# A change to a kernel

A Trainium2 kernel in raw Bass. Each change is traced through the code before it is run; then its result is given, and at the end why.

## The inputs

From the reference program:

~~~python
kernel_name = 'mk_audio_tower_d1_tok_audfeat256_c0a4a2'
~~~

The reference program's inputs, by name, type and shape:

~~~text
x: float32 [128, 1000, 16]
L0_tok_W: float32 [256, 256]
L0_tok_b: float32 [256]
L0_tok_gamma: float32 [256]
L0_tok_beta: float32 [256]
L0_attn_Wq: float32 [256, 256]
L0_attn_bq: float32 [256]
L0_attn_Wk: float32 [256, 256]
L0_attn_bk: float32 [256]
L0_attn_Wv: float32 [256, 256]
L0_attn_bv: float32 [256]
L0_attn_scale: float32 [1]
L0_ffn_router_w1: float32 [256, 128]
L0_ffn_router_b1: float32 [128]
L0_ffn_router_w2: float32 [128, 6]
L0_ffn_router_b2: float32 [6]
L0_ffn_expert_w1: float32 [6, 256, 256]
L0_ffn_expert_b1: float32 [6, 256]
L0_ffn_expert_w2: float32 [6, 256, 256]
L0_ffn_expert_b2: float32 [6, 256]
L0_ffn_expert_w3: float32 [6, 256, 256]
L0_ffn_expert_b3: float32 [6, 256]
~~~

## The kernel

This version passes the check below. Parts that the changes do not touch are left out, as marked.

~~~python
from collections import namedtuple
from contextlib import ExitStack
import numpy as np
import concourse.bass as bass
from concourse import mybir
F32 = mybir.dt.float32
F32R = mybir.dt.float32r
BF16 = mybir.dt.bfloat16
I32 = mybir.dt.int32
U32 = mybir.dt.uint32
ALU = mybir.AluOpType
ACT = mybir.ActivationFunctionType
AX_X = mybir.AxisListType.X
P = 128
BATCH, SEQ, FEAT = 128, 1000, 16
PATCH, STRIDE = 16, 8
TOK = (SEQ - PATCH) // STRIDE + 1
ROWS_X = SEQ * FEAT // P
D = 256
DC = D // P
NE, TOPK = 6, 2
E8 = 8
EPS = 1e-5
GB = 4
G = BATCH // GB
GT = GB * TOK
NTOK = BATCH * TOK
DEPTH = 5
RING = 3
SENT = 4
KEPT = 4
# ... lines 32 to 41 left out
EARLY = 6
DECIDE = 19
NCHUNK = NE * 3 * DC
# ... lines 45 to 51 stand in the diff
YO = 4
TAILS = 8
ROW, EXPERT, NEW_W, NEW_SMALL, ADD_AT, COLS = range(6)
# ... lines 55 to 60 left out
DRAIN = G + 1
# ... lines 62 to 72 left out
def wait(eng, sem, value):
    if value <= 0:
        return
    eng.wait_ge(sem, value)
def wait_apart(eng, sem, value, passed):
    eng.wait_ge(sem, value)
    eng.sem_inc(passed, 1)
def audio_tower(nc, x, tok_w, tok_b, tok_gamma, tok_beta, wq, bq, wk, bk, wv, bv, scale,
                rw1, rb1, rw2, rb2, eweights, esmall, out):
    with ExitStack() as ctx:
        def sb(name, shape, dt=F32):
            return ctx.enter_context(nc.sbuf_tensor(name, shape, dt))
        def sem(name):
            return ctx.enter_context(nc.semaphore(name))
        banks = [ctx.enter_context(nc.psum_tensor(f"bank{i}", [P, 512], F32)) for i in range(8)]
        rows_dram = nc.dram_tensor("expert_rows", [NE * REGION + SPARE * TILE, REC], F32, kind="Internal").ap()
        split_dram = nc.dram_tensor("split_weights", [NCHUNK, P, 2 * D], F32, kind="Internal").ap()
        tab_dram = nc.dram_tensor("tile_table", [NT, COLS], I32, kind="Internal").ap()
        half_dram = nc.dram_tensor("half_table", [NH, HCOLS], I32, kind="Internal").ap()
        ident = sb("ident", [P, P])
# ... lines 93 to 99 stand in the diff
        gamma_bc, beta_bc = sb("gamma_bc", [P, D]), sb("beta_bc", [P, D])
        bq_col, bk_col, score_col = (sb(n, [P, DC]) for n in ("bq_col", "bk_col", "score_col"))
        key_sum, shift_col, key_bias, rest_col = (sb(n, [P, DC]) for n in ("key_sum", "shift_col", "key_bias", "rest_col"))
# ... lines 103 to 109 left out
        h = sb("h", [P, KEPT, GB, D])
        rec = sb("rec", [P, SENT, GB, REC])
        stats = sb("stats", [P, 3, GB, 6])
        mv = sb("mv", [P, 3, GB, 2])
        square = sb("square", [P, D])
        tok_mean, bias_mean = sb("tok_mean", [P, DC]), sb("bias_mean", [P, 1])
        vareps = sb("vareps", [P, 3, GB])
        rstd = sb("rstd", [P, 3, GB])
        nmr = sb("nmr", [P, 2, GB])
# ... lines 119 to 165 left out
        with ExitStack() as part_a:
            def sba(name, shape, dt=F32):
# ... lines 168 to 174 stand in the diff
            y = sba("y", [P, GB, D])
            xn1 = sba("xn1", [P, GB, D])
            xn1T_hi, xn1T_lo = sba("xn1T_hi", [P, DC, GT], F32R), sba("xn1T_lo", [P, DC, GT], F32R)
            xn1T = sba("xn1T", [P, 2, DC, GT])
            qT = sba("qT", [P, DC, GT])
            v_sb = sba("v_sb", [P, GB, D])
            probs = sba("probs", [P, GB, TOK + 1])
            pT = sba("pT", [P, GB * TOK])
            xn2T = sba("xn2T", [P, DC, GT])
            rhT = sba("rhT", [P, GT])
# ... lines 185 to 190 left out
        yo = sb("yo", [P, YO, TB, D])
        gsel = sb("gsel", [P, TB, E8])
        gcol = sb("gcol", [P, YO, TB])
        S = {n: sem(n) for n in (
            "tok_loaded", "tok_bias_loaded", "const_loaded", "centred", "squares", "pool_const", "dve_const", "invs", "proj_high", "proj_low", "bias_zero",
            "w_high", "w_low", "dummy_cleared", "xT_high", "xT_low", "xn1T_low", "tok_ps", "ln1", "rstd13", "rstd2", "xn1_ready", "xn1T_ps", "xn1T_sb",
            "fold_ps", "fold_sb", "folded", "bv_ready", "bv_placed", "q_ps", "q_sb", "v_ps", "v_ready", "scores_ps", "score_max", "probs_ready", "pT_ps", "pT_sb",
            "av_ps", "av", "xn2_ready", "xn2T_ps", "xn2T_sb", "rh_ps", "rh_sb", "logits_ps", "topk", "gate_exp",
            "pos_ps", "pos", "early", "table", "pads_written", "tab_kept", "tab_loaded",
            "txT_ps", "tx_act", "tx_lo", "h1_ps", "h1_v", "h1_split", "h2_ps", "h2_v", "h2_split",
            "tail_kept", "y_ps", "y_dve", "y_gated", "dve_passed", "pool_passed", "sp_passed",
# ... lines 202 to 204 left out
        h2_stored = [sem(f"h2_stored{i}") for i in range(KEPT)]
        scattered = [sem(f"scattered{i}") for i in range(SENT)]
        raw_loaded = [sem(f"raw_loaded{i}") for i in range(RING)]
        w_stored = [sem(f"w_stored{i}") for i in range(RING)]
        rows_loaded = [sem(f"rows_loaded{i}") for i in range(SLOTS)]
# ... lines 210 to 216 stand in the diff
                return ()
            if it < FIRST_CHUNKS:
# ... lines 219 to 221 left out
        def deviations(it):
            return 2 * (it + 2)
        def uses(slot, ring):
            return (G - slot + ring - 1) // ring
        def pipeline(step):
            def straight(it):
                def group_of(s):
                    g = it - s
                    return (g, g % RING, g // RING) if 0 <= g < G else None
# ... lines 231 to 235 left out
        def bank_read(eng, *uses):
            for s, g, count in uses:
                if 0 <= g < G:
                    eng.wait_ge(s, count)
                    return
# ... lines 241 to 282 left out
        def _(sp):
            def const(dst, src):
                sp.dma_start(dst, src).then_inc(S["const_loaded"], 16)
            def load_x(g):
                wait(sp, S["xT_low"], g - RING + 1)
                sp.dma_start(x_in[:, g % RING, :], x[:, bass.ds(g * (GB * ROWS_X), GB * ROWS_X)]
                             ).then_inc(x_loaded[g % RING], 16)
            def load_chunk(n):
                wait(sp, S["w_low"], n - RING + 1)
                sp.dma_start(raw_w[:, n % RING, :], eweights[bass.ds(n, 1), :, :].rearrange("o p n -> (o p) n")
# ... lines 293 to 301 stand in the diff
            const(rw2_sb[:], rw2)
            const(rb2_bc[:], rb2.to_broadcast([P, NE]))
# ... lines 304 to 306 left out
            def spare_rows(i):
                if i < 2:
                    sp.dma_start(out[NTOK + i * TILE:NTOK + (i + 1) * TILE, :].rearrange("(p j) n -> p j n", p=P),
                                 pad_rows[:, :, 0:D]).then_inc(S["dummy_cleared"], 16)
                else:
                    at = NE * REGION + (i - 2) * TILE
                    src = pad_rows[:] if i % 2 == 0 else xg[:, 0, :, :]
                    sp.dma_start(rows_dram[at:at + TILE, :].rearrange("(p j) n -> p (j n)", p=P),
                                 src.rearrange("p j n -> p (j n)")).then_inc(S["dummy_cleared"], 16)
            load_x(1)
            def step(it, group_of):
# ... lines 318 to 326 left out
                for n in chunks_of(it):
                    sp.wait_ge(S["w_high"], n + 1)
                    sp.wait_ge(S["w_low"], n + 1)
# ... lines 330 to 334 left out
                if group_of(2):
                    g, slot, rnd = group_of(2)
                    sp.wait_ge(S["av"], g * AV_N + 1 + GB)
# ... lines 338 to 344 stand in the diff
                    early_rows(it - (DRAIN - 7))
                if DRAIN - 5 <= it < DRAIN - 5 + WSLOTS:
# ... lines 347 to 480 left out
                sp.wait_ge(y_added[i], (NT - i + 1) // 2 * ADDED)
            sp.wait_ge(S["half_added"], NH * HALF_ADDED)
# ... lines 483 to 496 stand in the diff
                               pattern=[[-1, P]], channel_multiplier=1).then_inc(done, 1)
            pool.iota(iota8[:], [[1, E8]], base=0, channel_multiplier=0,
                      allow_small_or_imprecise_dtypes=True).then_inc(done, 1)
            pool.iota(tokid[:], [[TOK, GB]], base=0, channel_multiplier=1,
                      allow_small_or_imprecise_dtypes=True).then_inc(done, 1)
            pool.iota(place[:, RING - 1, GB, :], [[REGION, E8]], base=0, channel_multiplier=0,
                      allow_small_or_imprecise_dtypes=True).then_inc(done, 1)
            pool.iota(t_iota[:], [[-1, SLOTS + 1]], base=-EARLY, channel_multiplier=1,
                      allow_small_or_imprecise_dtypes=True).then_inc(done, 1)
            pool.iota(t_base[:], [[REGION, E8]], base=0, channel_multiplier=0,
                      allow_small_or_imprecise_dtypes=True).then_inc(done, 1)
            pool.iota(t_pair[:], [[0, 1]], base=-1, channel_multiplier=1).then_inc(done, 1)
            pool.memset(t_zero[:], 0.0).then_inc(done, 1)
# ... lines 510 to 516 stand in the diff
                      channel_multiplier=TB).then_inc(done, 1)
            pool.memset(picked[:], 0.0).then_inc(done, 1)
            def inverse_std(norms, ready, n):
                count = len(range(NORMS)[norms])
                pool.tensor_scalar(vareps[0:TOK, norms, :], mv[0:TOK, norms, :, 1], EPS, None, ALU.add).then_inc(ready, 1)
                pool.wait_ge(ready, n * 2 + 1)
                pool.tensor_tensor(rstd[0:TOK, norms, :], vareps[0:TOK, norms, :],
                                   neghalf[0:TOK, :].unsqueeze(1).to_broadcast([TOK, count, GB]), ALU.pow
# ... lines 525 to 531 left out
                        rec[0:TOK, slot, j, :], None).then_inc(scattered[slot], 16)
            def step(it, group_of):
                xa, x0, x2, x4, x5 = (group_of(s) for s in (-1, 0, 2, 4, 5))
# ... lines 535 to 541 stand in the diff
                if xa:
                    g, slot, rnd = xa
                    wait_apart(pool, S["squares"], (g + 1) * GB, S["pool_passed"])
                if x2:
                    g, slot, rnd = x2
                    wait(pool, S["xn2_ready"], g * GB)
                    wait_apart(pool, S["av"], g * AV_N + 1 + 3 * GB, S["pool_passed"])
                if xa or x2:
                    inverse_std(slice(0, NORMS, 2) if xa and x2 else slice(0, 1) if xa else slice(2, NORMS),
                                S["rstd13"], it + 1)
                if x4:
                    g, slot, rnd = x4
                    pool.wait_ge(S["pos"], (g + 1) * POS_N)
# ... lines 555 to 578 left out
            def add_half(t):
# ... lines 580 to 582 left out
                wait_apart(pool, y_added[0], even, S["pool_passed"])
                wait_apart(pool, y_added[1], odd, S["pool_passed"])
                add_rows(t, S["half_added"])
            def add_rows(t, landing):
                wait_apart(pool, S["y_gated"], gated_up_to(t.q + 1), S["pool_passed"])
# ... lines 588 to 591 left out
            for t in ORDER:
                if t.half:
                    add_half(t)
                else:
# ... lines 596 to 602 stand in the diff
                return mm
            one = ones_r[:].bitcast(F32)
            def fold_weights():
                pe.wait_ge(S["const_loaded"], N_CONST)
# ... lines 607 to 618 left out
                for c in range(DC):
                    mm = pe.matmul(banks[2][0:1, 0:D], one[:, 0:1], proj_raw["v"][:, c, :],
                                   start=(c == 0), stop=(c == DC - 1))
                mm.then_inc(S["fold_ps"], 1)
            def fold_rest():
# ... lines 624 to 628 left out
                for c in range(DC):
                    mm = pe.matmul(banks[3][:, DC:DC + 1], one, rest_col[:, c:c + 1], start=(c == 0), stop=(c == DC - 1))
                mm.then_inc(S["fold_ps"], 1)
            def step(it, group_of):
                xa, x1, x2, x3, x4 = (group_of(s) for s in (-1, 1, 2, 3, 4))
                if it == 1:
                    pe.wait_ge(S["bv_ready"], 1)
                if x1:
                    g, slot, rnd = x1
                    for c in range(DC):
                        bank_read(pe, (S["av"], it - 3, (it - 3) * AV_N + 3 + 2 * c), (S["q_sb"], it - 2, (it - 2) * 2 + 2))
                        for j in range(GB):
                            pe.wait_ge(S["xn1_ready"], g * GB + j + 1)
                            mm = pe.transpose(banks[1 + c][:, j * TOK:(j + 1) * TOK],
                                              xn1[0:TOK, j, c * P:(c + 1) * P], ident[0:TOK, 0:TOK])
                        mm.then_inc(S["xn1T_ps"], 1)
                if x2:
                    g, slot, rnd = x2
                    pe.wait_ge(S["q_sb"], g * 2 + 2)
                    bank_read(pe, (S["rh_sb"], it - 4, it - 3), (S["probs_ready"], it - 3, (it - 3) * GB + GB))
                    for j in range(GB):
                        for c in range(DC):
                            mm = pe.matmul(banks[5][0:TOK, j * TOK:(j + 1) * TOK], qT[:, c, j * TOK:(j + 1) * TOK],
                                           xn1T[:, g % 2, c, j * TOK:(j + 1) * TOK], start=(c == 0), stop=(c == DC - 1))
                    mm.then_inc(S["scores_ps"], 1)
                if it == DRAIN - 2:
                    pe.wait_ge(S["ln1"], (G - 1) * LN1_N + 2)
                    turn(ORDER[0], 6)
                if it == DRAIN - 1:
                    first_layer(ORDER[0], 6)
                if it == DRAIN:
                    second_layer(ORDER[0], 6, S["h1_v"], 1)
                if it == DRAIN + 1:
                    first_layer(ORDER[1], 6)
                if it == DRAIN + 2:
                    second_layer(ORDER[1], 4, S["rh_sb"], G - 1)
                if it == 0:
                    fold_weights()
                if xa:
                    g, slot, rnd = xa
                    pe.wait_ge(S["xT_high"], g + 1)
                    pe.wait_ge(S["xT_low"], g + 1)
                    if it == -1:
                        pe.wait_ge(S["proj_low"], 1)
                    for pair in range(2):
                        bank_read(pe, (S["ln1"], g - 1, (g - 1) * LN1_N + 1 + pair))
                        for j in (0, 1):
# ... lines 676 to 686 stand in the diff
                if x3:
                    g, slot, rnd = x3
                    for c in range(DC):
                        if c == 0:
                            bank_read(pe, (S["v_ready"], it - 2, (it - 2) * 2 + 2), (S["pos"], it - 5, (it - 5) * POS_N + 1))
                        else:
                            bank_read(pe, (S["v_ready"], it - 2, (it - 2) * 2 + 1), (S["pT_sb"], it - 3, it - 2))
                        for j in range(GB):
                            pe.wait_ge(S["xn2_ready"], g * GB + j + 1)
                            mm = pe.transpose(banks[3 + c][:, j * TOK:(j + 1) * TOK],
# ... lines 697 to 703 stand in the diff
                    pe.wait_ge(S["xn1T_low"], g * 2 + 2)
                    bank_read(pe, (S["topk"], it - 4, (it - 4) * TOPK_N + 1), (S["q_sb"], it - 2, (it - 2) * 2 + 1))
                    for m in range(DC):
                        for c in range(DC):
                            mm = product(banks[m][:, 0:GT], [proj["q"][:, b, c, m * P:(m + 1) * P] for b in range(2)],
                                         [xn1T_hi[:, c, :], xn1T_lo[:, c, :]], c == 0, c == DC - 1)
                        mm.then_inc(S["q_ps"], 1)
                if x4:
                    g, slot, rnd = x4
                    pe.wait_ge(S["topk"], g * TOPK_N + 17)
                    bank_read(pe, (S["xn2T_sb"], it - 3, (it - 3) * 2 + 1), (S["pos"], it - 5, (it - 5) * POS_N + 1))
                    W = (GB + 1) * E8
                    pe.matmul(banks[3][0:TOK, 0:W], before[0:TOK, 0:TOK], picked[0:TOK, :], start=True, stop=False,
                              skip_group_check=True)
                    for k in range(1, GB + 1):
                        mm = pe.matmul(banks[3][0:TOK, k * E8:W], ones[0:TOK, 0:TOK], picked[0:TOK, 0:W - k * E8],
                                       start=False, stop=(k == GB), skip_group_check=True)
                    mm.then_inc(S["pos_ps"], 1)
                if x2:
                    g, slot, rnd = x2
                    bank_read(pe, (S["xn2T_sb"], it - 3, (it - 3) * 2 + 2), (S["v_ready"], it - 2, (it - 2) * 2 + 1))
                    for j in range(GB):
                        pe.wait_ge(S["probs_ready"], g * GB + j + 1)
                        mm = pe.transpose(banks[4][0:TOK + 1, j * TOK:(j + 1) * TOK], probs[0:TOK, j, :],
                                          ident[0:TOK, 0:TOK])
                    mm.then_inc(S["pT_ps"], 1)
                if x3:
# ... lines 731 to 733 left out
                    for c in range(DC):
                        mm = pe.matmul(banks[5][:, 0:GT], rw1_sb[:, c, :], xn2T[:, c, :],
                                       start=(c == 0), stop=(c == DC - 1))
                    mm.then_inc(S["rh_ps"], 1)
                if x2:
# ... lines 739 to 743 left out
                    for pair in range(2):
                        bank_read(pe, ((S["q_sb"], it - 1, (it - 1) * 2 + 2), (S["xn1T_sb"], it - 1, (it - 1) * 4 + 2))[pair],
                                  (S["av"], it - 3, (it - 3) * AV_N + 3 + 2 * pair))
                        for j in (0, 1):
                            b = 2 * pair + j
                            mm = pe.matmul(banks[1 + pair][0:TOK, j * D:(j + 1) * D], pT[0:TOK + 1, b * TOK:(b + 1) * TOK],
                                           v_sb[0:TOK + 1, b, :], start=True, stop=True)
                        mm.then_inc(S["av_ps"], 1)
                if x3:
# ... lines 753 to 755 left out
                    for j in range(GB):
                        mm = pe.matmul(banks[0][0:TOK, j * E8:j * E8 + NE], rhT[:, j * TOK:(j + 1) * TOK], rw2_sb[:],
# ... lines 758 to 767 left out
                if x1:
# ... lines 769 to 771 left out
                    for pair in range(2):
# ... lines 773 to 777 left out
                        for j in (0, 1):
                            b = 2 * pair + j
                            into = banks[4 - pair][0:TOK, j * D:(j + 1) * D]
                            for c in range(DC):
                                mm = product(into, [t[:, c, b * TOK:(b + 1) * TOK] for t in (xn1T_hi, xn1T_lo)],
                                             [proj["v"][:, b2, c, :] for b2 in range(2)], c == 0, c == DC - 1)
                        mm.then_inc(S["v_ps"], 1)
            def turn(t, at):
                rows_here(pe, t)
                for c in range(DC):
                    if at == 0:
                        pe.wait_ge(S["tx_act"], t.q * 4 - 3 + c)
                    for j in range(t.blocks):
                        mm = pe.transpose(banks[at + c][:, j * P:(j + 1) * P], rows_in(t)[:, j, c * P:(c + 1) * P],
                                          ident[:])
                    mm.then_inc(S["txT_ps"], 1)
            def layer(t, n, bank, hi, lo, read, count, done):
                w, cols = weights_in(t), t.blocks * P
                for m in range(DC):
                    wait(pe, read, count + m)
                    for c in range(DC):
                        for p, (wh, act) in enumerate(((0, hi), (0, lo), (1, hi))):
                            mm = pe.matmul(banks[bank + m][:, 0:cols], w[:, n, c, wh, m * P:(m + 1) * P], act[:, c, 0:cols],
# ... lines 801 to 811 left out
            def third_layer(t):
# ... lines 813 to 815 left out
                for b in range(2):
# ... lines 817 to 820 left out
                    for i in range(each):
                        j = b * each + i
                        for c in range(DC):
                            for p, (act, wh) in enumerate(((h2_hi, 0), (h2_lo, 0), (h2_hi, 1))):
                                mm = pe.matmul(banks[6 + b][:, i * D:(i + 1) * D],
# ... lines 826 to 843 left out
        def _(act):
            def const(dst, src):
                act.dma_start(dst, src).then_inc(S["const_loaded"], 16)
            const(wk_raw[:], wk.rearrange("(c p) n -> p c n", p=P))
            const(proj_raw["v"][:], wv.rearrange("(c p) n -> p c n", p=P))
            for dst, src in ((gamma_bc, tok_gamma), (beta_bc, tok_beta)):
                const(dst[:], src.to_broadcast([P, D]))
            const(bq_col[:], bq)
            const(bk_col[:], bk)
# ... lines 853 to 860 stand in the diff
                    g, slot, rnd = x4
                    act.wait_ge(S["topk"], g * TOPK_N + 3)
# ... lines 863 to 865 left out
                if x1:
                    g, slot, rnd = x1
                    for c in range(DC):
                        act.wait_ge(S["xn1T_ps"], g * 2 + c + 1)
                        wait(act, S["xn1T_low"], g * 2 - 1 + c)
                        act.activation(xn1T[:, g % 2, c, :], banks[1 + c][:, 0:GT], ACT.Identity,
                                       bias=ones_r[:, 0:1].bitcast(F32)).then_inc(S["xn1T_sb"], 1)
# ... lines 873 to 893 left out
                if x3:
                    g, slot, rnd = x3
                    for c in range(DC):
                        act.wait_ge(S["xn2T_ps"], g * 2 + c + 1)
                        act.activation(xn2T[:, c, :], banks[3 + c][:, 0:GT], ACT.Identity).then_inc(S["xn2T_sb"], 1)
                if it == DRAIN:
                    second_values(ORDER[0], 6)
                if x4:
                    g, slot, rnd = x4
                    act.wait_ge(S["topk"], g * TOPK_N + 15)
                    act.activation(gexp[0:TOK, :], gap[0:TOK, :], ACT.Exp).then_inc(S["gate_exp"], 1)
                if xs:
                    g, slot, rnd = xs
                    act.wait_ge(x_loaded[slot], rnd * 16 + 16)
                    wait(act, S["tok_ps"], g * 2)
                    wait(act, S["xT_low"], g)
                    act.activation(xT_hi[:], x_in[:, slot, :], ACT.Identity).then_inc(S["xT_high"], 1)
# ... lines 911 to 927 stand in the diff
                        act.wait_ge(S["folded"], 3)
                    for m in range(DC):
                        act.wait_ge(S["q_ps"], g * 2 + m + 1)
                        act.activation(qT[:, m, :], banks[m][:, 0:GT], ACT.Identity, bias=score_col[:, m:m + 1]
                                       ).then_inc(S["q_sb"], 1)
                if x2:
                    g, slot, rnd = x2
                    act.wait_ge(S["pT_ps"], g + 1)
                    act.activation(pT[0:TOK + 1, :], banks[4][0:TOK + 1, 0:GT], ACT.Identity).then_inc(S["pT_sb"], 1)
# ... lines 937 to 946 left out
                for n in chunks_of(it):
                    act.wait_ge(raw_loaded[n % RING], n // RING * 16 + 16)
# ... lines 949 to 954 stand in the diff
                    act.wait_ge(S["rstd2"], g * 2 + 2)
                    wait(act, S["xn1T_ps"], g * 2)
                    for j in range(GB):
                        act.activation(xn1[0:TOK, j, :], h[0:TOK, g % KEPT, j, :], ACT.Identity,
                                       bias=nmr[0:TOK, 0, j:j + 1], scale=rstd[0:TOK, 1, j:j + 1]
                                       ).then_inc(S["xn1_ready"], 1)
                if it == 0:
                    act.wait_ge(S["const_loaded"], N_CONST)
                    high_halves("v")
                    act.wait_ge(S["fold_sb"], 9)
                    act.activation(proj["q"][:, 0, :, :], qk_raw[:], ACT.Identity).then_inc(S["proj_high"], 1)
                if x1:
                    g, slot, rnd = x1
                    for pair in range(2):
                        act.wait_ge(S["v_ps"], g * 2 + pair + 1)
# ... lines 970 to 975 stand in the diff
                    act.wait_ge(S["txT_ps"], t.q * 2 + c + 1)
                    if c == 0:
                        wait(act, S["tx_lo"], t.q * 2)
                    act.activation(xv[:, c, 0:cols], banks[at + c][:, 0:cols], ACT.Identity).then_inc(S["tx_act"], 1)
                for c in range(DC):
                    act.wait_ge(S["tx_act"], t.q * 4 + 1 + c)
                    act.activation(x_hi[:, c, 0:cols], xv[:, c, 0:cols], ACT.Identity).then_inc(S["tx_act"], 1)
            def first_values(t, bank):
                cols = t.blocks * P
                small_here(act, t)
                for m in range(DC):
                    act.wait_ge(S["h1_ps"], t.q * 2 + m + 1)
                    wait(act, S["h1_split"], t.q * 4 - 2 + 2 * m)
# ... lines 989 to 997 left out
            def gate_rows(t):
                for j in range(t.blocks):
                    act.wait_ge(S["y_dve"], t.q * 4 + 3 + j // (t.blocks // 2))
                    act.activation(sums_out(t)[:, j, :], sums_out(t)[:, j, :], ACT.Identity,
                                   scale=gate_out(t)[:, j:j + 1]).then_inc(S["y_gated"], 1)
# ... lines 1003 to 1013 left out
        def _(v):
            def low_halves(n, high):
# ... lines 1016 to 1025 stand in the diff
                v.tensor_reduce(tok_mean[:], proj_raw["tok"][:], AX_X, ALU.add).then_inc(s, 1)
                v.wait_ge(s, 1)
                v.scalar_tensor_tensor(out=proj_raw["tok"][:], in0=tok_mean[:].unsqueeze(2).to_broadcast([P, DC, D]),
                                       scalar=-1.0 / D, in1=proj_raw["tok"][:], op0=ALU.mult, op1=ALU.add).then_inc(s, 1)
# ... lines 1030 to 1045 stand in the diff
                    v.bn_aggr(mv[R, which, j, :], stats[R, which, j, :]).then_inc(s, 1)
            def fold_weights():
                s = S["fold_sb"]
                v.reciprocal(invs_col[:], scale_col[:]).then_inc(S["invs"], 1)
                v.wait_ge(S["fold_ps"], 1)
                v.tensor_reduce(key_sum[:], banks[0][:].rearrange("p (m n) -> p m n", m=DC), AX_X, ALU.add).then_inc(s, 1)
                v.tensor_tensor(bv_row[:], bias_raw["v"][0:1, :], banks[2][0:1, 0:D], ALU.subtract
                                ).then_inc(S["bv_ready"], 1)
                v.tensor_copy(key_bias[:], banks[1][:, DC:2 * DC]).then_inc(s, 1)
                v.tensor_tensor(rest_col[:], bq_col[:], bk_col[:], ALU.mult).then_inc(s, 1)
                v.wait_ge(s, 1)
                v.tensor_tensor(shift_col[:], banks[1][:, 0:DC], key_sum[:], ALU.subtract).then_inc(s, 1)
# ... lines 1058 to 1075 left out
            def step(it, group_of):
                xs, xa, x0, x1, x2, x3, x4 = (group_of(s) for s in range(-2, DEPTH))
# ... lines 1078 to 1089 left out
                if x1:
                    g, slot, rnd = x1
                    for c in range(DC):
                        v.wait_ge(S["xn1T_sb"], g * 4 + 3 + c)
                        v.tensor_tensor(xn1T_lo[:, c, :], xn1T[:, g % 2, c, :], xn1T_hi[:, c, :].bitcast(F32), ALU.subtract
                                        ).then_inc(S["xn1T_low"], 1)
# ... lines 1096 to 1101 left out
                if x0:
                    g, slot, rnd = x0
                    at = g * LN1_N
# ... lines 1105 to 1122 stand in the diff
                    v.wait_ge(S["pos_ps"], g + 1)
                    wait(v, S["pos"], at)
                    carry = place[R, (slot - 1) % RING, GB, :]
                    v.tensor_tensor(place[R, slot, :, :],
                                    banks[3][R, 0:(GB + 1) * E8].rearrange("p (b e) -> p b e", e=E8),
                                    carry.unsqueeze(1).to_broadcast([TOK, GB + 1, E8]), ALU.add).then_inc(S["pos"], 1)
                if x4 and x4[0] == DECIDE:
                    choose_early(*x4)
                if x4 and x4[0] == G - 1:
                    v.wait_ge(S["pos"], x4[0] * POS_N + 1)
                    v.tensor_copy(pad_at[:], place[0:1, x4[1], GB, :]).then_inc(S["table"], 1)
                if x4:
# ... lines 1135 to 1141 left out
                    v.tensor_reduce(rowf[R, :, :], placed[R, :, :, :], AX_X, ALU.add).then_inc(S["pos"], 1)
                    v.wait_ge(S["pos"], at + 3)
                    wait(v, scattered[g % SENT], g // SENT * (16 * GB * TOPK))
                    v.tensor_copy(row_i[R, g % SENT, :, :], rowf[R, :, :]).then_inc(S["pos"], 1)
                if x2:
                    g, slot, rnd = x2
                    v.wait_ge(S["probs_ready"], g * GB + GB)
                    v.reciprocal(rinv[R, :], probs[R, :, TOK]).then_inc(S["av"], 1)
                if xs:
                    g, slot, rnd = xs
                    v.wait_ge(S["xT_high"], g + 1)
                    v.tensor_tensor(xT_lo[:], x_in[:, slot, :], xT_hi[:].bitcast(F32), ALU.subtract
                                    ).then_inc(S["xT_low"], 1)
# ... lines 1155 to 1168 stand in the diff
                    g, slot, rnd = x2
                    at = g * AV_N
                    v.wait_ge(S["av"], at + 1)
                    for j in range(GB):
                        v.wait_ge(S["av_ps"], g * 2 + j // 2 + 1)
                        v.scalar_tensor_tensor(out=h[R, g % KEPT, j, :],
# ... lines 1175 to 1198 stand in the diff
                    split(ORDER[1], h1v, h1_hi, h1_lo, S["h1_v"], S["h1_split"])
                if x3:
# ... lines 1201 to 1203 left out
            def shifts(g):
                v.wait_ge(S["rstd2"], g * 2 + 2)
                v.scalar_tensor_tensor(out=nmr[R, 0, :], in0=mv[R, 1, :, 0], scalar=-1.0, in1=rstd[R, 1, :],
                                       op0=ALU.mult, op1=ALU.mult).then_inc(S["ln1"], 1)
            def choose_early(g, slot, rnd):
                s = S["early"]
                v.wait_ge(S["pos"], g * POS_N + 1)
                v.tensor_tensor(t_count[R, :], place[R, slot, GB, :], t_base[R, :], ALU.subtract).then_inc(s, 1)
# ... lines 1212 to 1479 left out
~~~

## The check

Each version is built for the chip and then run in the instruction-level simulator with its race detector on. The run must end, and the outputs must be finite and agree with the reference within bounds. A version can fail by a data race, a semaphore race, a deadlock, NaN or inf, wrong values, a read of memory that it has not written, or a refusal by the build. The simulator fills memory that was never written with NaN and refuses most reads of bytes that still belong to an earlier tile.

## Change 1, to the kernel above

~~~diff
--- before.py
+++ after.py
@@ -45,7 +45,7 @@
 FIRST_CHUNKS = 4
 assert 3 * FIRST_CHUNKS + G - 2 * FIRST_CHUNKS == NCHUNK
 SMALL = 2 * DC + D + E8
-LN1_N, AV_N, TOPK_N, POS_N = 15, 14, 23, 4
+LN1_N, AV_N, TOPK_N, POS_N = 17, 14, 23, 4
 ADDED = 16 * TB
 HALF_ADDED = 16 * HB
 SPARE = -(-(NH + 2 * NT - NTOK * TOPK // HALF) * HALF // TILE)
@@ -93,7 +93,7 @@
         before = sb("before", [P, P], BF16)
         ones = sb("ones", [P, P], BF16)
         proj = {n: sb(f"{n}_proj", [P, 2, DC, D], F32R) for n in ("tok", "q", "v")}
-        bias_row = {n: sb(f"{n}_bias", [P, D], F32R) for n in ("tok",)}
+        bias_bc = sb("tok_bias_bc", [P, D])
         ones_r = sb("ones_r", [P, P], F32R)
         rw1_sb = sb("rw1_sb", [P, DC, P])
         rw2_sb = sb("rw2_sb", [P, NE])
@@ -168,7 +168,7 @@
                 return part_a.enter_context(nc.sbuf_tensor(name, shape, dt))
             proj_raw = {n: sba(f"{n}_raw", [P, DC, D]) for n in ("tok", "v")}
             wq_raw, wk_raw, qk_raw = (sba(n, [P, DC, D]) for n in ("wq_raw", "wk_raw", "qk_raw"))
-            bias_raw = {n: sba(f"{n}_bias_raw", [P, D]) for n in ("tok", "v")}
+            bias_raw = {n: sba(f"{n}_bias_raw", [P, D]) for n in ("v",)}
             bv_row = sba("bv_row", [1, D])
             x_in = sba("x_in", [P, RING, GB * ROWS_X])
             xT_hi, xT_lo = sba("xT_hi", [P, GB * ROWS_X], F32R), sba("xT_lo", [P, GB * ROWS_X], F32R)
@@ -210,7 +210,7 @@
         w_loaded = [[sem(f"w{n + 1}_loaded{i}") for n in range(3)] for i in range(WSLOTS)]
         small_loaded = [sem(f"small_loaded{i}") for i in range(SLOTS)]
         y_added = [sem(f"y_added{i}") for i in range(2)]
-        N_TOK_BIAS = 16 * 2
+        N_TOK_BIAS = 16
         N_CONST = 16 * 13
         def chunks_of(it):
             if it < 0:
@@ -293,9 +293,7 @@
                              ).then_inc(raw_loaded[n % RING], 16)
             load_x(0)
             sp.dma_start(proj_raw["tok"][:], tok_w.rearrange("(c p) n -> p c n", p=P)).then_inc(S["tok_loaded"], 16)
-            sp.wait_ge(S["pool_const"], 1)
-            for r in (0, 32):
-                sp.dma_start(bias_raw["tok"][r:r + 1, :], tok_b).then_inc(S["tok_bias_loaded"], 16)
+            sp.dma_start(bias_bc[:], tok_b.to_broadcast([P, D])).then_inc(S["tok_bias_loaded"], 16)
             const(wq_raw[:], wq.rearrange("(c p) n -> p c n", p=P))
             const(bias_raw["v"][0:1, :], bv)
             const(rw1_sb[:], rw1.rearrange("(c p) n -> p c n", p=P))
@@ -338,7 +336,7 @@
                     sp.dma_start(out[bass.ds(g * GT, GT), :].rearrange("(b p) n -> p b n", p=TOK),
                                  h[0:TOK, g % KEPT, :, :]).then_inc(h2_stored[g % KEPT], 16)
                 if it == DEPTH:
-                    sp.wait_ge(S["pool_const"], 21)
+                    sp.wait_ge(S["pool_const"], 19)
                 if DEPTH <= it < DEPTH + 2 + SPARE:
                     spare_rows(it - DEPTH)
                 if DRAIN - 7 <= it < DRAIN - 5:
@@ -483,14 +481,12 @@
         @block.gpsimd
         def _(pool):
             done = S["pool_const"]
-            pool.memset(bias_raw["tok"][0:33, :], 0.0).then_inc(done, 1)
-            pool.memset(bias_row["tok"][:].bitcast(F32), 0.0).then_inc(done, 1)
             pool.memset(ones_r[:].bitcast(F32), 1.0).then_inc(done, 1)
             pool.memset(neghalf[:], -0.5).then_inc(done, 1)
             pool.memset(ident[:], 0.0).then_inc(done, 1)
             pool.memset(before[:], 0.0).then_inc(done, 1)
             pool.memset(ones[:], 1.0).then_inc(done, 1)
-            pool.wait_ge(done, 7)
+            pool.wait_ge(done, 5)
             pool.affine_select(out=ident[:], in_=ident[:], compare_op=ALU.not_equal, fill=1.0, base=0,
                                pattern=[[-1, P]], channel_multiplier=1).then_inc(done, 1)
             pool.affine_select(out=before[:], in_=before[:], compare_op=ALU.is_ge, fill=1.0, base=0,
@@ -510,7 +506,7 @@
             pool.memset(logits[:], -1e30).then_inc(done, 1)
             pool.memset(pad_rows[:], 0.0).then_inc(done, 1)
             pool.memset(xg[:, 0, :, :], 0.0).then_inc(done, 1)
-            pool.wait_ge(done, 19)
+            pool.wait_ge(done, 17)
             pool.iota(xg[:, 0, :, D + E8:REC].bitcast(I32).rearrange("p j o -> p (j o)"), [[1, TB]], base=NTOK + TILE,
                       channel_multiplier=TB).then_inc(done, 1)
             pool.iota(pad_rows[:, :, D + E8:REC].bitcast(I32).rearrange("p j o -> p (j o)"), [[1, TB]], base=NTOK,
@@ -535,7 +531,7 @@
                 if x0:
                     g, slot, rnd = x0
                     wait(pool, S["xn1_ready"], g * GB)
-                    wait_apart(pool, S["ln1"], g * LN1_N + 2 + 3 * GB, S["pool_passed"])
+                    wait_apart(pool, S["ln1"], g * LN1_N + 4 + 3 * GB, S["pool_passed"])
                     inverse_std(slice(1, 2), S["rstd2"], g)
                 if x5:
                     scatter(x5[0], range(5, 8))
@@ -596,7 +592,7 @@
                     add_tile(t)
         @block.tensor
         def _(pe):
-            pe.wait_ge(S["pool_const"], 17)
+            pe.wait_ge(S["pool_const"], 15)
             def product(bank, lhs, rhs, first, last):
                 for n, (a, b) in enumerate(((0, 0), (0, 1), (1, 0))):
                     mm = pe.matmul(bank, lhs[a], rhs[b], start=(first and n == 0), stop=(last and n == 2))
@@ -676,11 +672,8 @@
                             at = (2 * pair + j) * ROWS_X
                             into = banks[6 + pair][0:TOK, j * D:(j + 1) * D]
                             for c in range(DC):
-                                product(into, [t[:, at + c:at + c + TOK] for t in (xT_hi, xT_lo)],
-                                        [proj["tok"][:, b, c, :] for b in range(2)], c == 0, False)
-                            if it == -1:
-                                pe.wait_ge(S["proj_low"], 2)
-                            mm = pe.matmul(into, ones_r[:, 0:TOK], bias_row["tok"][:], start=False, stop=True)
+                                mm = product(into, [t[:, at + c:at + c + TOK] for t in (xT_hi, xT_lo)],
+                                             [proj["tok"][:, b, c, :] for b in range(2)], c == 0, c == DC - 1)
                         mm.then_inc(S["tok_ps"], 1)
                 if it == 0:
                     fold_rest()
@@ -697,7 +690,7 @@
                                               rec[0:TOK, g % SENT, j, c * P:(c + 1) * P], ident[0:TOK, 0:TOK])
                         mm.then_inc(S["xn2T_ps"], 1)
                 if it == 1:
-                    pe.wait_ge(S["proj_low"], 4)
+                    pe.wait_ge(S["proj_low"], 3)
                 if x1:
                     g, slot, rnd = x1
                     pe.wait_ge(S["xn1T_sb"], g * 4 + 4)
@@ -853,8 +846,6 @@
             const(scale_col[:], scale.to_broadcast([P, 1]))
             def high_halves(n):
                 act.activation(proj[n][:, 0, :, :], proj_raw[n][:], ACT.Identity).then_inc(S["proj_high"], 1)
-            def high_bias(n):
-                act.activation(bias_row[n][0:33, :], bias_raw[n][0:33, :], ACT.Identity).then_inc(S["proj_high"], 1)
             def step(it, group_of):
                 xs, xa, x0, x1, x2, x3, x4 = (group_of(s) for s in range(-2, DEPTH))
                 if x4:
@@ -911,17 +902,7 @@
                 if it == -2:
                     act.wait_ge(S["centred"], 2)
                     high_halves("tok")
-                    act.wait_ge(S["centred"], 4)
-                    act.wait_ge(S["pool_const"], 3)
-                    high_bias("tok")
-                if xa:
-                    g, slot, rnd = xa
-                    wait(act, S["rstd13"], deviations(g - 2))
-                    for j in range(GB):
-                        act.wait_ge(S["tok_ps"], g * 2 + j // 2 + 1)
-                        wait(act, S["squares"], g * GB + j)
-                        act.activation(square[0:TOK, :], banks[6 + j // 2][0:TOK, (j % 2) * D:(j % 2 + 1) * D], ACT.Square,
-                                       scale=D ** -0.5, accum_out=mv[0:TOK, 0, j, 1:2]).then_inc(S["squares"], 1)
+                    act.wait_ge(S["pool_const"], 1)
                 if x1:
                     g, slot, rnd = x1
                     if it == 1:
@@ -949,6 +930,8 @@
                     wait(act, w_stored[n % RING], n // RING * 16)
                     act.activation(half_w[:, n % RING, 0, :], raw_w[:, n % RING, :], ACT.Identity
                                    ).then_inc(S["w_high"], 1)
+                if xa:
+                    squares(xa[0], 0)
                 if x0:
                     g, slot, rnd = x0
                     act.wait_ge(S["ln1"], (g + 1) * LN1_N)
@@ -970,6 +953,17 @@
                         act.activation(v_sb[0:TOK, 2 * pair:2 * pair + 2, :],
                                        banks[4 - pair][0:TOK, :].rearrange("p (b n) -> p b n", b=2),
                                        ACT.Identity).then_inc(S["v_ready"], 1)
+                        if pair == 0 and xa:
+                            squares(xa[0], 1)
+                elif xa:
+                    squares(xa[0], 1)
+            def squares(g, pair):
+                wait(act, S["rstd13"], deviations(g - 2))
+                for j in (2 * pair, 2 * pair + 1):
+                    act.wait_ge(S["ln1"], g * LN1_N + 1 + pair)
+                    wait(act, S["squares"], g * GB + j)
+                    act.activation(square[0:TOK, :], y[0:TOK, j, :], ACT.Square, scale=D ** -0.5,
+                                   accum_out=mv[0:TOK, 0, j, 1:2]).then_inc(S["squares"], 1)
             def read_rows(t, at):
                 cols = t.blocks * P
                 for c in range(DC):
@@ -1016,10 +1010,6 @@
                 v.wait_ge(S["proj_high"], high)
                 v.tensor_tensor(proj[n][:, 1, :, :], proj_raw[n][:], proj[n][:, 0, :, :].bitcast(F32),
                                 ALU.subtract).then_inc(S["proj_low"], 1)
-            def low_bias(n, high):
-                v.wait_ge(S["proj_high"], high)
-                v.tensor_tensor(bias_row[n][32:33, :], bias_raw[n][32:33, :], bias_row[n][32:33, :].bitcast(F32),
-                                ALU.subtract).then_inc(S["proj_low"], 1)
             def centre():
                 s = S["centred"]
                 v.wait_ge(S["tok_loaded"], 16)
@@ -1030,16 +1020,15 @@
             def centre_bias():
                 s = S["centred"]
                 v.wait_ge(S["tok_bias_loaded"], N_TOK_BIAS)
-                v.tensor_reduce(bias_mean[0:33, :], bias_raw["tok"][0:33, :], AX_X, ALU.add).then_inc(s, 1)
+                v.tensor_reduce(bias_mean[:], bias_bc[:], AX_X, ALU.add).then_inc(s, 1)
                 v.wait_ge(s, 3)
-                v.scalar_tensor_tensor(out=bias_raw["tok"][0:33, :], in0=bias_mean[0:33, :].to_broadcast([33, D]),
-                                       scalar=-1.0 / D, in1=bias_raw["tok"][0:33, :], op0=ALU.mult, op1=ALU.add
-                                       ).then_inc(s, 1)
+                v.scalar_tensor_tensor(out=bias_bc[:], in0=bias_mean[:].to_broadcast([P, D]), scalar=-1.0 / D,
+                                       in1=bias_bc[:], op0=ALU.mult, op1=ALU.add).then_inc(s, 1)
             centre()
             R = slice(0, TOK)
-            def statistics(which, src, s, at, g):
+            def statistics(which, src, s, at, made):
                 for j in range(GB):
-                    v.wait_ge(s, at - GB + 1 + j)
+                    v.wait_ge(s, at + made[j])
                     v.bn_stats(stats[R, which, j, :], src(j)).then_inc(s, 1)
                 for j in range(GB):
                     wait_apart(v, s, at + 1 + j, S["dve_passed"])
@@ -1105,18 +1094,34 @@
                     wait(v, h2_stored[g % KEPT], g // KEPT * 16)
                     wait(v, S["xn2_ready"], (g - KEPT + 1) * GB)
                     v.wait_ge(S["rstd13"], deviations(g - 1))
+                    if it == 0:
+                        v.wait_ge(S["const_loaded"], N_CONST)
                     for j in range(GB):
                         v.wait_ge(S["ln1"], at + 1 + j // 2)
                         v.scalar_tensor_tensor(out=h[R, g % KEPT, j, :], in0=y[R, j, :], scalar=rstd[R, 0, j:j + 1],
-                                               in1=beta_bc[R, :], op0=ALU.mult, op1=ALU.add).then_inc(S["ln1"], 1)
+                                               in1=gamma_bc[R, :], op0=ALU.mult, op1=ALU.mult).then_inc(S["ln1"], 1)
+                    for pair in range(2):
+                        v.wait_ge(S["ln1"], at + 4 + 2 * pair)
+                        v.tensor_tensor(h[R, g % KEPT, 2 * pair:2 * pair + 2, :], h[R, g % KEPT, 2 * pair:2 * pair + 2, :],
+                                        beta_bc[R, :].unsqueeze(1).to_broadcast([TOK, 2, D]), ALU.add).then_inc(S["ln1"], 1)
                 if x0:
                     g, slot, rnd = x0
-                    statistics(1, lambda j: h[R, g % KEPT, j, :], S["ln1"], g * LN1_N + 2 + GB, g)
+                    statistics(1, lambda j: h[R, g % KEPT, j, :], S["ln1"], g * LN1_N + 4 + GB, (-1, -1, 0, 0))
                 if it == 0:
                     fold_weights()
                     shifts(0)
+                if xa:
+                    g, slot, rnd = xa
+                    for pair in range(2):
+                        v.wait_ge(S["tok_ps"], g * 2 + pair + 1)
+                        v.tensor_tensor(y[R, 2 * pair:2 * pair + 2, :],
+                                        banks[6 + pair][R, :].rearrange("p (b n) -> p b n", b=2),
+                                        bias_bc[R, :].unsqueeze(1).to_broadcast([TOK, 2, D]), ALU.add
+                                        ).then_inc(S["ln1"], 1)
                 if x4:
                     gates(*x4)
+                if x0 and it > 0:
+                    shifts(x0[0])
                 if x4:
                     g, slot, rnd = x4
                     at = g * POS_N
@@ -1155,14 +1160,12 @@
                 if it == -2:
                     low_halves("tok", 1)
                     centre_bias()
-                    low_bias("tok", 2)
-                    v.wait_ge(S["pool_const"], 22)
+                    v.wait_ge(S["pool_const"], 20)
+                    v.wait_ge(S["centred"], 4)
                 for n in chunks_of(it):
                     v.wait_ge(S["w_high"], n + 1)
                     v.tensor_tensor(half_w[:, n % RING, 1, :], raw_w[:, n % RING, :],
                                     half_w[:, n % RING, 0, :].bitcast(F32), ALU.subtract).then_inc(S["w_low"], 1)
-                if x0 and it > 0:
-                    shifts(x0[0])
                 if it == DRAIN - 2:
                     rows_low(ORDER[0])
                 if x2:
@@ -1175,24 +1178,13 @@
                                                in0=banks[1 + j // 2][R, (j % 2) * D:(j % 2 + 1) * D],
                                                scalar=rinv[R, j:j + 1], in1=h[R, g % KEPT, j, :],
                                                op0=ALU.mult, op1=ALU.add).then_inc(S["av"], 1)
-                    statistics(2, lambda j: h[R, g % KEPT, j, :], S["av"], at + 1 + GB, g)
+                    statistics(2, lambda j: h[R, g % KEPT, j, :], S["av"], at + 1 + GB, range(1 - GB, 1))
                 if it == DRAIN - 1:
                     split(ORDER[0], h1v, h1_hi, h1_lo, S["h1_v"], S["h1_split"])
-                if xa:
-                    g, slot, rnd = xa
-                    at = g * LN1_N
-                    if it == -1:
-                        v.wait_ge(S["const_loaded"], N_CONST)
-                    for pair in range(2):
-                        v.wait_ge(S["squares"], g * GB + 2 * pair + 2)
-                        v.tensor_tensor(y[R, 2 * pair:2 * pair + 2, :],
-                                        banks[6 + pair][R, :].rearrange("p (b n) -> p b n", b=2),
-                                        gamma_bc[R, :].unsqueeze(1).to_broadcast([TOK, 2, D]), ALU.mult
-                                        ).then_inc(S["ln1"], 1)
                 if it == 0:
                     fold_rest()
-                    low_halves("v", 3)
-                    v.wait_ge(S["proj_high"], 4)
+                    low_halves("v", 2)
+                    v.wait_ge(S["proj_high"], 3)
                     v.tensor_tensor(proj["q"][:, 1, :, :], qk_raw[:], proj["q"][:, 0, :, :].bitcast(F32),
                                     ALU.subtract).then_inc(S["proj_low"], 1)
                 if it == DRAIN + 1:
~~~

### Trace

1. The hunks in order.
 - `LN1_N` goes from 15 to 17.
 - `bias_row` (F32R) becomes `bias_bc` [P, D], and `bias_raw["tok"]` is dropped.
 - `N_TOK_BIAS` becomes 16, one broadcast DMA into `bias_bc`.
 - `pool_const` waits fall by two: 21→19, 7→5, 19→17, 17→15, 3→1 and 22→20.
 - Pool's `ln1` wait becomes `g * LN1_N + 4 + 3 * GB`.
 - PE drops the bias matmul on banks 6 and 7, and a `proj_low` wait goes 4→3.
 - ACT drops `high_bias`. Its squares now read `y` in two halves, one before `x0` and one near `x1`.
 - DVE centres `bias_bc`, builds `h` with gamma then beta, writes `y` from banks 6 and 7 plus bias before `gates`, and moves `shifts` after `gates`.

2. Pool counts. Two memsets go from the front, so ones_r, neghalf, ident, before and ones give 5, and `pool.wait_ge(done, 5)` matches. Every later threshold drops by the same two. The removed memsets served only `bias_raw["tok"]` and `bias_row`, which have no readers left. ACT's `pool_const` 1 is the `ones_r` memset, the first in Pool's stream.

3. `proj_high` and `proj_low`. ACT's order is tok 1, v 2, q 3. `low_halves("v", 2)` and `v.wait_ge(S["proj_high"], 3)` agree. DVE gives tok 1, v 2, q 3 to `proj_low`, and PE's wait for 3 at it == 1 covers q. The removed `proj_low` 2 guarded only the bias matmul. The PE group still closes, because `stop` is now `c == DC - 1` with the third product.

4. `bias_bc` before its first read. The DMA increments `tok_bias_loaded` by 16 and `centre_bias` waits for 16. `centred` is 2 after `centre`, 3 after the reduce, and 4 after the subtraction. `v.wait_ge(S["centred"], 4)` comes at it == -2, before the first `y` at it == -1. All rows are written by the broadcast, so nothing unwritten is read. Space: the 1024 bytes per partition of `bias_row` are replaced by 1024 for `bias_bc`, and `bias_raw` shrinks.

5. Algebra. Formerly gamma multiplied into `y` and beta was added with rstd. Now `y` is banks 6 and 7 plus centred bias, `h = y*rstd*gamma`, then beta. The square is taken over the same centred value as before. `gamma_bc` is first read at it == 0, behind `v.wait_ge(S["const_loaded"], N_CONST)`. The values are equivalent if every operand is fresh.

6. `ln1` increments per group: 2 for `y`, 4 for `h`, 2 for beta, 4 bn_stats, 4 bn_aggr, 1 shift, which is 17. Within `x0`, with at = 17g: `h` gives at+3 to at+6, and the beta adds wait for at+4 and at+6 and give at+7 and at+8. `statistics` gets 17g+8 with offsets (-1, -1, 0, 0), so it waits for 17g+7 and 17g+8. The bn_aggr steps end at 17g+16, which is Pool's `17g + 4 + 12`. These agree, provided the count is 17g+2 when `x0` begins.

7. Does the stream emit them in that order? At it == -1, `y` of group 0 gives 1 and 2. At it == 0, `x0` brings the count to 16, then `shifts(0)` stands directly after `fold_weights()` and gives 17, then `y` of group 1 gives 18 and 19. That is the order the constants assume.

8. At it == 1, the DVE order is `x0` for group 1 (19 to 33), then `if xa` with the `y` adds of group 2 (34 and 35), then `gates`, then `if x0 and it > 0: shifts(x0[0])`, which gives 36. The shift of group 1 is therefore increment 36, whereas its nominal place is 34 = 2*17. In general, for 1 ≤ g < G-1, `y` of g+1 gives 17g+17 and 17g+18, and the shift gives 17g+19.

9. Who relies on the shift? ACT does, in `x0`: `act.wait_ge(S["ln1"], (g + 1) * LN1_N)`. For g = 1 this is 34, which the first `y` add of group 2 meets. ACT then reads `bias=nmr[0:TOK, 0, j:j + 1]`, which `shifts(1)` has yet to write.

10. Does another wait close this? Next comes `act.wait_ge(S["rstd2"], g * 2 + 2)`, which is 4. Pool raises it after the statistics, and `shifts` itself waits for the same value, so it does not order the shift before ACT. `wait(act, S["xn1T_ps"], g * 2)` concerns PE on group 0. Just before `x0`, ACT runs `squares(xa[0], 0)` for group 2, which waits for `ln1` 2*17+1 = 35, the second `y` add, still short of 36. `squares(xa[0], 1)` waits for 36, but it stands after the `xn1` activations in ACT's queue. The chunk waits concern weights only. No printed line orders the write of `nmr` row 0 before ACT's read.

11. Could engine order help? The write is on DVE and the read on ACT. The Trainium skill states that engines run independently and synchronise only through semaphores. Both engines are released by the same `rstd2` value, so ACT may read the shift of group 0 while DVE writes that of group 1.

12. Last trip: at g = G-1 there is no `xa`. The count goes from 17(G-1)+16 to 17G with the shift, so that group is sound. The flaw covers groups 1 to G-2.

13. Other `ln1` readers under the shifted order.
 - DVE's `at + 1 + j // 2` at `x0` sees 17g+2 already reached, with both `y` adds done.
 - PE's `bank_read` on (g-1)*17+1+pair passes no earlier than the matching `y` add.
 - `squares` pair 0 at 17g'+1 waits for pair 1 of `y`, which is late but safe.
 - Is there a cycle for pair 1? It needs the shift, the shift needs `rstd2`, and Pool raises that in `x0` before its `xa` wait on `squares`. The chain ends.

14. Reuse of `y`: group g+1 overwrites it after DVE waited for `rstd13` at `deviations(g - 1)`. Pool raised that after `squares` reached (g+1)*GB, so ACT's reads are over. `mv` row 0 is guarded by `deviations(g - 2)`.

15. All `ln1` increments come from the one in-order DVE stream, so the fault is not increments competing for a wait. It is a wait whose number names the wrong instruction. Stale shifts would also spoil values, but the unordered pair on `nmr` exists on every schedule from it == 1 and is met first. The forecast is a data race on `nmr` between DVE's `shifts` and ACT's `xn1`.

Verdict before the run: it fails with a data race (chance of passing: 4 in 100).

### Result

The version failed with a data race.

~~~text
RaceCondition: Single-core race (core 0)
READ(nmr) without proper synchronization with prior op WRITE(nmr) which is DVE instruction #65, but this READ is only synchronized with DVE instructions through #64.
Prior Instruction I-27549 : DVE TensorScalarPtr wait:S[rstd2]>=4 out=[dt.float32@nmr_set:[[8, 124], [1, 4]]] in=[dt.float32@mv_set+8:[[24, 124], [2, 4]], -1, dt.float32@rstd_set+4:[[12, 124], [1, 4]]] op0=AluOpType.mult reverse0=False op1=AluOpType.mult reverse1=False apply_transpose=False is_tensor_scalar_addr=False is_scalar_tensor_tensor=True is_tensor_tensor_scan=False negate_second_output=False  update:S[ln1]++1
Current Instruction I-23204 : ACT Activation wait:S[xn1T_ps]>=2 out=[dt.float32@xn1_set:[[1024, 124], [1, 256]]] in=[dt.float32@h_set+1024:[[4096, 124], [1, 256]], dt.float32@nmr_set:[[8, 124], [1, 1]], dt.float32@rstd_set+4:[[12, 124], [1, 1]], 0] func=ActivationFunctionType.Identity  update:S[xn1_ready]++1
~~~

## Trying a fix

Steps 8 to 10 found this. DVE #65, waiting for `S[rstd2]>=4`, is `shifts(1)`; ACT's read is `xn1` of group 1, synchronized through #64, the second `y` add (count 35). The shift must precede the `y` adds, restoring increment 17(g+1) for every reader at once.

~~~diff
--- before.py
+++ after.py
@@ -1110,5 +1110,6 @@
                 if it == 0:
                     fold_weights()
-                    shifts(0)
+                if x0:
+                    shifts(x0[0])
                 if xa:
                     g, slot, rnd = xa
@@ -1121,6 +1122,4 @@
                 if x4:
                     gates(*x4)
-                if x0 and it > 0:
-                    shifts(x0[0])
                 if x4:
                     g, slot, rnd = x4
~~~

Every shift becomes increment 17(g+1), and `y` of g+1 gives 17(g+1)+1 and +2, so ACT's `xn1` wait counts the shift. The new risk is a deadlock, because DVE now waits for `rstd2` before `y`. Pool raises it first in its own step, after `xn1_ready` of the previous group, which does not need the new `y`. A second fault that the race hid, perhaps in left-out lines, is the remaining doubt. Chance of passing: 87 in 100.

The patched version passed the check.

The patch cures the fault, and the pass, not repeated on a chip, bears out the forecast of no deadlock. It does not prove "must precede": a semaphore of its own for the shift, waited for by ACT before `xn1`, would also order the pair. What it gives up is part of the change: from it == 1 on, DVE's `y` adds again stand behind the wait for `rstd2`. `gates`, which stood ahead of `shifts` before the change as well as in it, now stands behind that wait too.

## Why change 1 failed

Before the change, the `xa` block with its two gamma multiplies into `y`, which also counted on `ln1`, was emitted after `shifts`. The shift was therefore each group's 15th and last increment, and ACT's threshold named it.

The deciding rule is the Trainium skill's big-picture page: engines run in parallel and synchronise only through semaphores. A chip could therefore read a stale shift; this was not run.

The trace in hindsight. The forecast was right. Steps 8 to 10 decided it.

Step 8 has one slip: "`x0` for group 1 (19 to 33)". The 14 increments are 20 to 33, since 19 is the second `y` add of group 1. The 34, 35 and 36 that follow are right.

Step 10's claim covers printed lines only and leaves out unseen ACT lines; the message settles that none closed the gap. The second effect that step 15 names, stale shifts spoiling values, comes from the same fault and is gone in the patched version.

To carry over. When a block that increments a shared counting semaphore is moved ahead of another one in the same engine's stream, recount every trip, the middle ones included, and check that no threshold can be met before the instruction whose result is read; one that names a later instruction, as for `squares` in step 13, is safe if it closes no cycle. Here the first and last trips count correctly.
